# A change to a kernel

A Trainium2 kernel in Tile for eight cores. Each change is traced through the code before it is run; then its result is given, and at the end why.

## The inputs

From the reference program:

~~~python
kernel_name = 'mk_macaron_d1_jaxref_r8_4f45bb'
~~~

The reference program's inputs, by name, type and shape, before any split over the cores:

~~~text
L0_attn_x: bfloat16 [8, 1024, 128]
L0_attn_time_decay: bfloat16 [128]
L0_attn_time_first: bfloat16 [128]
L0_attn_time_mix_k: bfloat16 [1, 1, 128]
L0_attn_time_mix_v: bfloat16 [1, 1, 128]
L0_attn_time_mix_r: bfloat16 [1, 1, 128]
L0_attn_Wk: bfloat16 [128, 128]
L0_attn_Wv: bfloat16 [128, 128]
L0_attn_Wr: bfloat16 [128, 128]
L0_attn_Wo: bfloat16 [128, 128]
L0_ffn_Wq: bfloat16 [128, 512]
L0_ffn_Wkv: bfloat16 [128, 1024]
L0_ffn_Ws: bfloat16 [128, 8]
L0_ffn_Wo: bfloat16 [8, 64, 128]
L0_ffn_bo: bfloat16 [8, 128]
~~~

## The kernel

This version passes the check below.

~~~python
from concourse import bass, mybir
F32 = mybir.dt.float32
BF = mybir.dt.bfloat16
ACT = mybir.ActivationFunctionType
ALU = mybir.AluOpType
LN_S = 5.545177444479562
def input_shard_spec():
    return {"L0_attn_x": (("core_a", "core_b", "hbm"), None, None)}
class K:
    def __init__(self, tc, ins, outs, pools):
        self.tc, self.nc, self.ins, self.outs = tc, tc.nc, ins, outs
        self.const, self.work, self.big, self.psS, self.psA, self.psO = pools
        self.uid = 0
    def aux(self, shape, dtype=F32):
        self.uid += 1
        return self.psA.tile(list(shape), dtype, name="aux%d" % self.uid, tag="aux")
    def tmp(self, shape, dtype, tag, bufs=2):
        self.uid += 1
        return self.work.tile(list(shape), dtype, name="%s_%d" % (tag, self.uid), tag=tag, bufs=bufs)
    def setup(self):
        nc, ins, const = self.nc, self.ins, self.const
        P, G = "L0_attn_", "L0_ffn_"
        nc.scalar.preload_act_table_set("natural_log_exp_and_others")
        self.x0 = const.tile([128, 4, 2, 128], BF, name="x0")
        xv = ins[P + "x"][0].rearrange("(w p b) c -> p w b c", w=4, b=2)
        nc.sync.dma_start(out=self.x0[:, 0:1], in_=xv[:, 0:1])
        self.wkv = const.tile([128, 1024], BF, name="wkv")
        self.wq = const.tile([128, 512], BF, name="wq")
        self.ws = const.tile([128, 8], BF, name="ws")
        nc.scalar.dma_start(out=self.wq[:], in_=ins[G + "Wq"][:, :])
        nc.sync.dma_start(out=self.x0[:, 1:4], in_=xv[:, 1:4])
        nc.scalar.dma_start(out=self.wkv[:], in_=ins[G + "Wkv"][:, :])
        nc.sync.dma_start(out=self.ws[:], in_=ins[G + "Ws"][:, :])
        self.ident = const.tile([128, 128], BF, name="ident")
        nc.gpsimd.memset(self.ident[:], 0.0)
        nc.gpsimd.affine_select(
            out=self.ident[:], in_=self.ident[:], compare_op=ALU.not_equal, fill=1.0, base=0,
            pattern=[[-1, 128]], channel_multiplier=1)
        self.epsb = const.tile([128, 1], F32, name="epsb")
        nc.gpsimd.memset(self.epsb[:], 1e-5)
        self.tie = const.tile([128, 8, 2], F32, name="tie")
        nc.gpsimd.iota(self.tie[:], pattern=[[-1, 8], [0, 2]], base=0, channel_multiplier=0,
                       allow_small_or_imprecise_dtypes=True)
        nc.gpsimd.tensor_scalar(out=self.tie[:], in0=self.tie[:], scalar1=2.0 ** -21, scalar2=0.0, op0=ALU.mult, op1=ALU.add)
        self.ltri = const.tile([128, 128], BF, name="ltri")
        nc.gpsimd.memset(self.ltri[:], 0.0)
        nc.gpsimd.affine_select(
            out=self.ltri[:], in_=self.ltri[:], compare_op=ALU.is_ge, fill=1.0, base=0,
            pattern=[[-1, 128]], channel_multiplier=1)
        self.ones = const.tile([128, 128], BF, name="ones")
        nc.gpsimd.memset(self.ones[:], 1.0)
        self.iota2 = const.tile([128, 128, 2], BF, name="iota2")
        nc.gpsimd.iota(self.iota2[:], pattern=[[1, 128], [0, 2]], base=0, channel_multiplier=0,
                       allow_small_or_imprecise_dtypes=True)
        self.iotap = const.tile([128, 1], F32, name="iotap")
        nc.gpsimd.iota(self.iotap[:], pattern=[[0, 1]], base=0, channel_multiplier=1,
                       allow_small_or_imprecise_dtypes=True)
        self.vaug = [self.big.tile([128, 8, 8, 65], BF, name="vaug%d" % f) for f in range(2)]
        for v in self.vaug:
            nc.gpsimd.memset(v[:, :, :, 64:65], 1.0)
        self.lnsb = const.tile([128, 1], F32, name="lnsb")
        nc.gpsimd.memset(self.lnsb[:], -LN_S)
        self.xnt2 = self.big.tile([128, 1025], BF, name="xnt2")
        nc.gpsimd.memset(self.xnt2[:, 0:1], 0.0)
        self.aa = self.big.tile([128, 1025], F32, name="aa")
        self.bb = self.big.tile([128, 1025], F32, name="bb")
        nc.gpsimd.memset(self.aa[:, 0:1], 0.0)
        nc.gpsimd.memset(self.bb[:, 0:1], 0.0)
    def setup_m(self):
        nc, const = self.nc, self.const
        wT = const.tile([128, 2, 4, 128], BF, name="wT")
        for a, w in enumerate((self.wq, self.wkv)):
            pt = self.aux((128, 4, 128), BF)
            for hp in range(4):
                nc.tensor.transpose(pt[:, hp, :], w[:, hp * 128:hp * 128 + 128], self.ident[:])
            (nc.scalar.copy if a else nc.vector.tensor_copy)(wT[:, a], pt[:])
        self.M = const.tile([128, 2, 4, 128], BF, name="M")
        pm = self.psS.tile([128, 2, 4, 128], F32, name="pm", tag="S")
        for hp in range(4):
            for hb in range(2):
                s = slice(64 * hb, 64 * hb + 64)
                nc.tensor.matmul(pm[:, hb, hp, :], lhsT=wT[s, 0, hp, :], rhs=wT[s, 1, hp, :], start=True, stop=True)
        nc.scalar.copy(self.M[:], pm[:])
    def setup_late(self):
        nc, ins, const = self.nc, self.ins, self.const
        P, G = "L0_attn_", "L0_ffn_"
        self.wof = const.tile([128, 4, 128], BF, name="wof")
        nc.sync.dma_start(out=self.wof[:], in_=ins[G + "Wo"].rearrange("(a b) d e -> (b d) a e", b=2))
        boB = const.tile([16, 128], BF, name="boB")
        nc.sync.dma_start(out=boB[:], in_=ins[G + "bo"][:, :].unsqueeze(1).to_broadcast([8, 2, 128]))
        self.boblk = const.tile([16, 2, 128], BF, name="boblk")
        m2 = const.tile([16, 8, 2], F32, name="m2")
        nc.gpsimd.memset(m2[:], 0.0)
        nc.gpsimd.affine_select(
            out=m2[:], in_=m2[:], compare_op=ALU.not_equal, fill=1.0, base=0,
            pattern=[[-2, 8], [-1, 2]], channel_multiplier=1)
        sel2 = const.tile([16, 2], F32, name="sel2")
        nc.vector.tensor_reduce(out=sel2[:], in_=m2[:].rearrange("p h i -> p i h"), axis=mybir.AxisListType.X, op=ALU.add)
        for i in range(2):
            nc.gpsimd.tensor_scalar(out=self.boblk[:, i, :], in0=boB[:], scalar1=sel2[:, i:i + 1], scalar2=0.0,
                                    op0=ALU.mult, op1=ALU.add)
        def col(name, ap):
            raw = const.tile([128, 1], BF, name=name + "_b")
            nc.sync.dma_start(out=raw[:], in_=ap)
            t = const.tile([128, 1], F32, name=name)
            nc.gpsimd.tensor_copy(t[:], raw[:])
            return t
        td = col("td", ins[P + "time_decay"].rearrange("(p o) -> p o", o=1))
        self.u = col("tf", ins[P + "time_first"].rearrange("(p o) -> p o", o=1))
        mix = {n: col("mix" + n, ins[P + "time_mix_" + n].rearrange("a b (p o) -> p (a b o)", o=1)) for n in "kvr"}
        self.ew = const.tile([128, 1], F32, name="ew")
        nc.scalar.activation(self.ew[:], td[:], ACT.Exp)
        nc.scalar.activation(self.ew[:], self.ew[:], ACT.Exp, scale=-1.0)
        self.eu = const.tile([128, 1], F32, name="eu")
        nc.scalar.activation(self.eu[:], self.u[:], ACT.Exp)
        self.A, self.B = {}, {}
        pt = self.aux((128, 4, 128), BF)
        for k, (n, nm) in enumerate((("k", "Wk"), ("v", "Wv"), ("r", "Wr"), ("o", "Wo"))):
            raw = const.tile([128, 128], BF, name="raw" + n)
            nc.sync.dma_start(out=raw[:], in_=ins[P + nm][:, :])
            nc.tensor.transpose(pt[:, k, :], raw[:], self.ident[:])
        wt = const.tile([128, 4, 128], BF, name="wt")
        nc.vector.tensor_copy(wt[:], pt[:])
        self.wot = wt[:, 3, :]
        for k, n in enumerate("kvr"):
            om = const.tile([128, 1], F32, name="om" + n)
            nc.gpsimd.tensor_scalar(out=om[:], in0=mix[n][:], scalar1=-1.0, scalar2=1.0, op0=ALU.mult, op1=ALU.add)
            for d, s in ((self.A, mix[n]), (self.B, om)):
                d[n] = const.tile([128, 128], BF, name="AB%s%d" % (n, d is self.A))
                nc.gpsimd.tensor_scalar(out=d[n][:], in0=wt[:, k, :], scalar1=s[:], scalar2=0.0, op0=ALU.mult, op1=ALU.add)
    def layernorm(self, X, xn, w0, w1, engines):
        nc = self.nc
        V = nc.vector
        n = 2 * (w1 - w0)
        st = self.tmp([128, n, 6], F32, "st%d" % n)
        for k in range(n):
            V.bn_stats(st[:, k, :], X[:, w0 + k // 2, k % 2, :])
        sm, df, qq, rs, nb = (self.tmp([128, n], F32, t + str(n)) for t in ("sm", "df", "qq", "rs", "nb"))
        V.tensor_tensor(out=df[:], in0=st[:, :, 1], in1=st[:, :, 4], op=ALU.subtract)
        V.tensor_tensor(out=qq[:], in0=st[:, :, 2], in1=st[:, :, 5], op=ALU.add)
        V.tensor_tensor(out=df[:], in0=df[:], in1=df[:], op=ALU.mult)
        V.scalar_tensor_tensor(out=qq[:], in0=df[:], scalar=32.0, in1=qq[:], op0=ALU.mult, op1=ALU.add)
        nc.scalar.activation(rs[:], qq[:], ACT.Ln, bias=self.epsb[:], scale=1.0 / 128)
        nc.scalar.activation(rs[:], rs[:], ACT.Exp, scale=-0.5)
        V.tensor_tensor(out=sm[:], in0=st[:, :, 1], in1=st[:, :, 4], op=ALU.add)
        V.scalar_tensor_tensor(out=nb[:], in0=sm[:], scalar=-0.5, in1=rs[:], op0=ALU.mult, op1=ALU.mult)
        for k in range(n):
            o, i = xn[:, w0 + k // 2, k % 2, :], X[:, w0 + k // 2, k % 2, :]
            e = engines[k % len(engines)]
            if e == "A":
                nc.scalar.activation(o, i, ACT.Identity, bias=nb[:, k:k + 1], scale=rs[:, k:k + 1])
            else:
                (nc.vector if e == "V" else nc.gpsimd).tensor_scalar(
                    out=o, in0=i, scalar1=rs[:, k:k + 1], scalar2=nb[:, k:k + 1], op0=ALU.mult, op1=ALU.add)
    def transposed(self, xn, w):
        pt = self.aux((128, 2, 128), BF)
        for b in range(2):
            self.nc.tensor.transpose(pt[:, b, :], xn[:, w, b, :], self.ident[:])
        return pt
    def ffn_alloc(self, f):
        big = self.big
        s = type("F", (), {})()
        s.f = f
        s.xn = big.tile([128, 4, 2, 128], BF, name="xn%d" % f)
        s.xnT = big.tile([128, 4, 2, 128], BF, name="xnT%d" % f)
        s.v = self.vaug[f]
        s.scr = [self.nc.dram_tensor("scr%d_%d" % (f, w), [32, 128], BF) for w in range(4)]
        s.wpt, s.posB, s.wB, s.sel, s.G, s.selT, s.O = {}, {}, {}, {}, {}, {}, {}
        return s
    def ffn_tokens(self, s, w, vact):
        nc = self.nc
        V = nc.vector
        pt = self.transposed(s.xn, w)
        V.tensor_copy(s.xnT[:, w], pt[:])
        pl = self.aux((128, 2, 8))
        for b in range(2):
            nc.tensor.matmul(pl[:, b, :], lhsT=s.xnT[:, w, b, :], rhs=self.ws[:], start=True, stop=True)
        l = self.tmp([128, 8, 2], F32, "l")
        V.tensor_tensor(out=l[:], in0=pl[:].rearrange("p i h -> p h i"), in1=self.tie[:], op=ALU.add)
        top = self.tmp([128, 2, 8], F32, "top")
        for b in range(2):
            V.max(top[:, b, :], l[:, :, b])
        mask = self.tmp([128, 8, 2], BF, "mask")
        V.tensor_tensor(out=mask[:], in0=l[:], in1=top[:, :, 2].unsqueeze(1).to_broadcast([128, 8, 2]), op=ALU.is_ge)
        sg = self.tmp([128, 8, 2], F32, "sg")
        nc.scalar.activation(sg[:], l[:], ACT.Exp, scale=-1.0)
        pp = self.aux((128, 8, 2))
        nc.tensor.matmul(pp[:], lhsT=self.ltri[:], rhs=mask[:].rearrange("p h i -> p (h i)"), start=True, stop=False)
        nc.tensor.matmul(pp[:, :, 1], lhsT=self.ones[:], rhs=mask[:, :, 0], start=False, stop=True)
        wp = self.tmp([128, 2, 8, 2], BF, "wp")
        off = self.tmp([128, 8, 2], F32, "off")
        nc.gpsimd.tensor_scalar(out=off[:], in0=mask[:], scalar1=-256.0, scalar2=256.0, op0=ALU.mult, op1=ALU.add)
        V.tensor_tensor(out=wp[:, 1], in0=pp[:], in1=off[:], op=ALU.add)
        s.sel[w] = self.tmp([128, 8, 128, 2], BF, "sel", 2)
        V.tensor_tensor(
            out=s.sel[w][:], in0=self.iota2[:].unsqueeze(1).to_broadcast([128, 8, 128, 2]),
            in1=wp[:, 1].unsqueeze(2).to_broadcast([128, 8, 128, 2]), op=ALU.is_equal)
        V.tensor_scalar(out=sg[:], in0=sg[:], scalar1=1.0, scalar2=None, op0=ALU.add)
        V.reciprocal(sg[:], sg[:])
        V.scalar_tensor_tensor(out=wp[:, 0], in0=sg[:], scalar=0.5, in1=mask[:], op0=ALU.mult, op1=ALU.mult)
        pwt = self.aux((32, 128), BF)
        nc.tensor.transpose(pwt[:], wp[:].rearrange("p a h b -> p (a h b)"), self.ident[:])
        wpt = s.wpt[w] = self.tmp([32, 128], BF, "wpt", 5)
        V.tensor_copy(wpt[:], pwt[:])
        scr = s.scr[w]
        nc.sync.dma_start(out=scr[:, :], in_=wpt[:])
        s.posB[w] = self.tmp([128, 8, 256], BF, "posB", 3)
        nc.sync.dma_start(
            out=s.posB[w][:], in_=scr[16:32, :].rearrange("(o h b) t -> o h (b t)", o=1, h=8).to_broadcast([128, 8, 256]))
        s.wB[w] = self.tmp([128, 4, 256], BF, "wB", 3)
        for hb in range(2):
            nc.sync.dma_start(
                out=s.wB[w][64 * hb:64 * hb + 64],
                in_=scr[0:16, :].rearrange("(o a c b) t -> o c a (b t)", o=1, c=2, b=2)[:, hb].to_broadcast([64, 4, 256]))
        for b in range(2):
            pv = self.aux((128, 8, 64))
            nc.tensor.matmul(pv[:].rearrange("p h d -> p (h d)"), lhsT=s.xnT[:, w, b, :], rhs=self.wkv[:, 512:1024], start=True, stop=True)
            (nc.scalar.copy if vact[b] else V.tensor_copy)(s.v[:, 2 * w + b, :, 0:64], pv[:])
    def ffn_query(self, s, w):
        nc = self.nc
        xns = self.tmp([128, 8, 128], BF, "xns")
        Gs = s.G[w] = self.tmp([128, 8, 128], BF, "G")
        for a in range(2):
            px = self.aux((128, 4, 128))
            for b in range(2):
                nc.tensor.matmul(px[:], lhsT=s.xn[:, w, b, :], rhs=s.sel[w][:, 4 * a:4 * a + 4, :, b], start=(b == 0), stop=(b == 1))
            nc.vector.tensor_copy(xns[:, 4 * a:4 * a + 4], px[:])
        for a in range(2):
            pg = self.aux((128, 4, 128))
            for k in range(4):
                h = 4 * a + k
                nc.tensor.matmul(pg[:, k, :], lhsT=self.M[:, h % 2, h // 2, :], rhs=xns[:, h, :], start=True, stop=True)
            nc.scalar.copy(Gs[:, 4 * a:4 * a + 4], pg[:])
        s.selT[w] = self.tmp([128, 8, 256], BF, "selT")
        nc.vector.tensor_scalar(out=s.selT[w][:], in0=s.posB[w][:], scalar1=self.iotap[:], scalar2=None, op0=ALU.is_equal)
    def ffn_scores(self, s, w, j):
        nc = self.nc
        S = self.psS.tile([128, 2, 512], F32, name="S%d_%d_%d" % (s.f, w, j), tag="S")
        for a in range(2):
            nc.tensor.matmul(S[:, a, :], lhsT=s.xnT[:, j // 2, j % 2, :],
                             rhs=s.G[w][:, 4 * a:4 * a + 4].rearrange("p h t -> p (h t)"), start=True, stop=True)
        Pm = self.tmp([128, 8, 128], BF, "Pm", 3)
        nc.scalar.activation(Pm[:].rearrange("p (a h) t -> p a (h t)", a=2), S[:], ACT.Exp, scale=0.125)
        return Pm
    def ffn_values(self, s, w, j, Pm):
        if j == 0:
            s.O[w] = self.psO.tile([128, 2, 512], F32, name="O%d_%d" % (s.f, w), tag="O")
        for h in range(8):
            self.nc.tensor.matmul(s.O[w][:, h // 4, 65 * (h % 4):65 * (h % 4) + 65], lhsT=Pm[:, h, :], rhs=s.v[:, j, h, :],
                                  start=(j == 0 and h % 4 == 0), stop=(j == 7), skip_group_check=True)
    def ffn_finish(self, s, w, X, xout):
        nc = self.nc
        V = nc.vector
        O = s.O[w][:, :, 0:260].rearrange("p a (h d) -> p a h d", d=65)
        rc = self.tmp([128, 2, 4], F32, "rc")
        V.reciprocal(rc[:], O[:, :, :, 64])
        on = self.tmp([128, 2, 4, 64], BF, "on")
        V.tensor_tensor(out=on[:], in0=O[:, :, :, 0:64], in1=rc[:].unsqueeze(3).to_broadcast([128, 2, 4, 64]), op=ALU.mult)
        oT = self.tmp([128, 4, 256], BF, "oT")
        for a in range(2):
            pc = self.aux((128, 2, 256))
            for k in range(2):
                for hb in range(2):
                    h = 4 * a + 2 * k + hb
                    nc.tensor.matmul(pc[64 * hb:64 * hb + 64, k, :], lhsT=on[:, a, 2 * k + hb, :], rhs=s.selT[w][:, h, :], start=True, stop=True)
            V.tensor_tensor(out=oT[:, 2 * a:2 * a + 2], in0=pc[:], in1=s.wB[w][:, 2 * a:2 * a + 2], op=ALU.mult)
        py = self.aux((128, 2, 128))
        nc.tensor.matmul(py[:], lhsT=s.wpt[w][0:16, :], rhs=self.boblk[:], start=True, stop=False, skip_group_check=True)
        for b in range(2):
            for hp in range(4):
                nc.tensor.matmul(py[:, b, :], lhsT=oT[:, hp, 128 * b:128 * b + 128], rhs=self.wof[:, hp, :],
                                 start=False, stop=(hp == 3), skip_group_check=True)
        V.tensor_tensor(out=xout[:, w], in0=py[:], in1=X[:, w], op=ALU.add)
    def ffn_attention(self, s, X, xout, after):
        steps = [(w, j) for w in range(4) for j in range(8)]
        self.ffn_query(s, 0)
        Pm = {steps[0]: self.ffn_scores(s, 0, 0)}
        for k, (w, j) in enumerate(steps):
            if j == 2 and w + 1 < 4:
                self.ffn_query(s, w + 1)
            if k + 1 < len(steps):
                Pm[steps[k + 1]] = self.ffn_scores(s, *steps[k + 1])
            self.ffn_values(s, w, j, Pm.pop((w, j)))
            if j == 7:
                self.ffn_finish(s, w, X, xout)
                after(w)
    def rwkv(self, X, xn, xout, w):
        nc = self.nc
        V = nc.vector
        N = 256
        t0 = 256 * w
        xt = self.xnt2
        pt = self.transposed(xn, w)
        V.tensor_copy(xt[:, 1 + t0:1 + t0 + N].rearrange("c (p b) -> c b p", b=2), pt[:])
        pk, pr = self.aux((128, 2, N)), self.aux((128, N))
        for n, o in (("k", pk[:, 0, :]), ("v", pk[:, 1, :]), ("r", pr[:])):
            nc.tensor.matmul(o, lhsT=self.A[n][:], rhs=xt[:, 1 + t0:1 + t0 + N], start=True, stop=False)
            nc.tensor.matmul(o, lhsT=self.B[n][:], rhs=xt[:, t0:t0 + N], start=False, stop=True)
        E, Gk, er, Ev, Gv, den, num = (self.tmp([128, N], F32, t) for t in ("E", "Gk", "er", "Ev", "Gv", "den", "num"))
        nc.scalar.activation(E[:], pk[:, 0, :], ACT.Exp)
        V.tensor_tensor(out=Ev[:], in0=E[:], in1=pk[:, 1, :], op=ALU.mult)
        nc.scalar.activation(Gk[:], pk[:, 0, :], ACT.Exp, bias=self.u[:])
        nc.scalar.activation(er[:], pr[:], ACT.Exp, scale=-1.0)
        aa, bb = self.aa, self.bb
        for acc, d in ((bb, E), (aa, Ev)):
            V.tensor_tensor_scan(out=acc[:, 1 + t0:1 + t0 + N], data0=self.ew[:].to_broadcast([128, N]), data1=d[:],
                                 initial=acc[:, t0:t0 + 1] if w else 0.0, op0=ALU.mult, op1=ALU.add)
        nc.gpsimd.tensor_scalar(out=Gv[:], in0=Ev[:], scalar1=self.eu[:], scalar2=0.0, op0=ALU.mult, op1=ALU.add)
        nc.gpsimd.tensor_tensor(out=den[:], in0=Gk[:], in1=bb[:, t0:t0 + N], op=ALU.add)
        V.scalar_tensor_tensor(out=den[:], in0=er[:], scalar=1.0, in1=den[:], op0=ALU.add, op1=ALU.mult)
        nc.scalar.activation(den[:], den[:], ACT.Ln, scale=2.0 ** -8)
        nc.scalar.activation(den[:], den[:], ACT.Exp, scale=-1.0, bias=self.lnsb[:])
        nc.gpsimd.tensor_tensor(out=num[:], in0=Gv[:], in1=aa[:, t0:t0 + N], op=ALU.add)
        rw = self.tmp([128, N], BF, "rw")
        V.tensor_tensor(out=rw[:], in0=num[:], in1=den[:], op=ALU.mult)
        po = self.aux((128, 2, 128))
        rwv = rw[:].rearrange("c (p b) -> c b p", b=2)
        for b in range(2):
            nc.tensor.matmul(po[:, b, :], lhsT=rwv[:, b, :], rhs=self.wot, start=True, stop=True)
        V.tensor_tensor(out=xout[:, w], in0=po[:], in1=X[:, w], op=ALU.add)
    def run(self):
        nc, tc, big = self.nc, self.tc, self.big
        self.setup()
        shape = [128, 4, 2, 128]
        x1, x2 = big.tile(shape, F32, name="x1"), big.tile(shape, F32, name="x2")
        x3 = big.tile(shape, BF, name="x3")
        xnr = big.tile(shape, BF, name="xnr")
        f0, f1 = self.ffn_alloc(0), self.ffn_alloc(1)
        self.layernorm(self.x0, f0.xn, 0, 1, "VA")
        self.ffn_tokens(f0, 0, (1, 1))
        self.layernorm(self.x0, f0.xn, 1, 4, "VAPVAP")
        self.setup_m()
        for w in range(1, 4):
            self.ffn_tokens(f0, w, (1, 0))
        self.setup_late()
        def time_mix(w):
            self.layernorm(x1, xnr, w, w + 1, "P")
            self.rwkv(x1, xnr, x2, w)
            self.layernorm(x2, f1.xn, w, w + 1, "P")
            self.ffn_tokens(f1, w, (1, 0))
        self.ffn_attention(f0, self.x0, x1, lambda w: time_mix(w) if w < 3 else None)
        time_mix(3)
        every = big.tile([128, 4, 8, 256], BF, name="every")
        out = self.outs[0]
        with tc.collective(replica_groups=[list(range(8))], shared_outs=[every[:]], sems=4) as cc:
            def send(w):
                cc.remote_dma_broadcast_einops(every[:, w], x3[:, w].rearrange("p b c -> p (b c)"), remote_sem=cc.sems[w],
                                               repeat="R p f -> S p R f")
                cc.wait_inc(cc.sems[w], 16, acquire=[every[:, w]])
                ov = out.rearrange("r (w p b) c -> p w r (b c)", w=4, b=2)
                nc.sync.dma_start(out=ov[:, w], in_=every[:, w])
            self.ffn_attention(f1, x2, x3, send)
def kernel(tc, ins, outs):
    with (
        tc.sbuf_pool(name="const", bufs=1) as const,
        tc.sbuf_pool(name="work", bufs=1) as work,
        tc.sbuf_pool(name="big", bufs=1) as big,
        tc.psum_pool(name="psS", bufs=2) as psS,
        tc.psum_pool(name="psA", bufs=2) as psA,
        tc.psum_pool(name="psO", bufs=1) as psO,
    ):
        K(tc, ins, outs, (const, work, big, psS, psA, psO)).run()
~~~

## The check

Each version is built for the chip and then run in the instruction-level simulator with its race detector on. The run must end, and the outputs must be finite and agree with the reference within bounds. A version can fail by a data race, a semaphore race, a deadlock, NaN or inf, wrong values, a read of memory that it has not written, or a refusal by the build. The simulator fills memory that was never written with NaN and refuses most reads of bytes that still belong to an earlier tile. Tile gives a tile its slot at its first write; tiles of one tag take their slots in the order in which the code first writes them, while other ready work may be reordered; a deadlock over slots is found when the kernel is built. The race detector takes semaphore waits and drains, with what follows from them, as order. Queue order serves between TensorE's matmuls and transposes, except in the row-tile case below; on another engine it does not order a compute instruction's write after an earlier compute instruction's read, whatever the distance. It also counts as data races, when nothing orders them, two engines on one PSUM bank and 32-partition quadrant, reads included; two matmuls from different row tiles of one tiling mode into one bank and quadrant; and two Pool instructions in which different Q7 cores both read or both write the same 16 partitions, the cores being counted from each operand's start partition. A wait on an engine's compute instruction covers its earlier compute instructions. Most reads of SBUF or PSUM bytes last written under another tensor's name are refused, padding included.

## Change 1, to the kernel above

~~~diff
--- before.py
+++ after.py
@@ -11,26 +11,38 @@
         self.tc, self.nc, self.ins, self.outs = tc, tc.nc, ins, outs
         self.const, self.work, self.big, self.psS, self.psA, self.psO = pools
         self.uid = 0
+        self.now = self.act = 0.0
+        self.active = []
     def aux(self, shape, dtype=F32):
         self.uid += 1
         return self.psA.tile(list(shape), dtype, name="aux%d" % self.uid, tag="aux")
     def tmp(self, shape, dtype, tag, bufs=2):
         self.uid += 1
         return self.work.tile(list(shape), dtype, name="%s_%d" % (tag, self.uid), tag=tag, bufs=bufs)
+    def mm(self, out, **kw):
+        n = 1
+        for d in kw["rhs"].shape[1:]:
+            n *= d
+        self.now += max(n / 2100.0, 0.03)
+        self.nc.tensor.matmul(out, **kw)
+    def tp(self, *a):
+        self.now += 0.06
+        self.nc.tensor.transpose(*a)
     def setup(self):
         nc, ins, const = self.nc, self.ins, self.const
         P, G = "L0_attn_", "L0_ffn_"
-        nc.scalar.preload_act_table_set("natural_log_exp_and_others")
         self.x0 = const.tile([128, 4, 2, 128], BF, name="x0")
         xv = ins[P + "x"][0].rearrange("(w p b) c -> p w b c", w=4, b=2)
         nc.sync.dma_start(out=self.x0[:, 0:1], in_=xv[:, 0:1])
+        nc.sync.dma_start(out=self.x0[:, 1:4], in_=xv[:, 1:4])
         self.wkv = const.tile([128, 1024], BF, name="wkv")
+        nc.sync.dma_start(out=self.wkv[:, 512:1024], in_=ins[G + "Wkv"][:, 512:1024])
         self.wq = const.tile([128, 512], BF, name="wq")
         self.ws = const.tile([128, 8], BF, name="ws")
+        nc.scalar.dma_start(out=self.ws[:], in_=ins[G + "Ws"][:, :])
         nc.scalar.dma_start(out=self.wq[:], in_=ins[G + "Wq"][:, :])
-        nc.sync.dma_start(out=self.x0[:, 1:4], in_=xv[:, 1:4])
-        nc.scalar.dma_start(out=self.wkv[:], in_=ins[G + "Wkv"][:, :])
-        nc.sync.dma_start(out=self.ws[:], in_=ins[G + "Ws"][:, :])
+        nc.scalar.dma_start(out=self.wkv[:, 0:512], in_=ins[G + "Wkv"][:, 0:512])
+        nc.scalar.preload_act_table_set("natural_log_exp_and_others")
         self.ident = const.tile([128, 128], BF, name="ident")
         nc.gpsimd.memset(self.ident[:], 0.0)
         nc.gpsimd.affine_select(
@@ -70,17 +82,19 @@
         nc, const = self.nc, self.const
         wT = const.tile([128, 2, 4, 128], BF, name="wT")
         for a, w in enumerate((self.wq, self.wkv)):
-            pt = self.aux((128, 4, 128), BF)
+            pt = self.psS.tile([128, 4, 128], BF, name="pwT%d" % a, tag="S")
             for hp in range(4):
-                nc.tensor.transpose(pt[:, hp, :], w[:, hp * 128:hp * 128 + 128], self.ident[:])
-            (nc.scalar.copy if a else nc.vector.tensor_copy)(wT[:, a], pt[:])
+                self.tp(pt[:, hp, :], w[:, hp * 128:hp * 128 + 128], self.ident[:])
+            nc.scalar.copy(wT[:, a], pt[:])
+            yield 0.5
         self.M = const.tile([128, 2, 4, 128], BF, name="M")
-        pm = self.psS.tile([128, 2, 4, 128], F32, name="pm", tag="S")
-        for hp in range(4):
-            for hb in range(2):
+        for hb in range(2):
+            pm = self.psS.tile([128, 4, 128], F32, name="pm%d" % hb, tag="S")
+            for hp in range(4):
                 s = slice(64 * hb, 64 * hb + 64)
-                nc.tensor.matmul(pm[:, hb, hp, :], lhsT=wT[s, 0, hp, :], rhs=wT[s, 1, hp, :], start=True, stop=True)
-        nc.scalar.copy(self.M[:], pm[:])
+                self.mm(pm[:, hp, :], lhsT=wT[s, 0, hp, :], rhs=wT[s, 1, hp, :], start=True, stop=True)
+            nc.scalar.copy(self.M[:, hb], pm[:])
+        yield 0.5
     def setup_late(self):
         nc, ins, const = self.nc, self.ins, self.const
         P, G = "L0_attn_", "L0_ffn_"
@@ -113,12 +127,14 @@
         nc.scalar.activation(self.ew[:], self.ew[:], ACT.Exp, scale=-1.0)
         self.eu = const.tile([128, 1], F32, name="eu")
         nc.scalar.activation(self.eu[:], self.u[:], ACT.Exp)
+        yield 1.0
         self.A, self.B = {}, {}
         pt = self.aux((128, 4, 128), BF)
         for k, (n, nm) in enumerate((("k", "Wk"), ("v", "Wv"), ("r", "Wr"), ("o", "Wo"))):
             raw = const.tile([128, 128], BF, name="raw" + n)
             nc.sync.dma_start(out=raw[:], in_=ins[P + nm][:, :])
-            nc.tensor.transpose(pt[:, k, :], raw[:], self.ident[:])
+            self.tp(pt[:, k, :], raw[:], self.ident[:])
+        yield 1.0
         wt = const.tile([128, 4, 128], BF, name="wt")
         nc.vector.tensor_copy(wt[:], pt[:])
         self.wot = wt[:, 3, :]
@@ -128,6 +144,7 @@
             for d, s in ((self.A, mix[n]), (self.B, om)):
                 d[n] = const.tile([128, 128], BF, name="AB%s%d" % (n, d is self.A))
                 nc.gpsimd.tensor_scalar(out=d[n][:], in0=wt[:, k, :], scalar1=s[:], scalar2=0.0, op0=ALU.mult, op1=ALU.add)
+            yield 0.5
     def layernorm(self, X, xn, w0, w1, engines):
         nc = self.nc
         V = nc.vector
@@ -138,11 +155,12 @@
         sm, df, qq, rs, nb = (self.tmp([128, n], F32, t + str(n)) for t in ("sm", "df", "qq", "rs", "nb"))
         V.tensor_tensor(out=df[:], in0=st[:, :, 1], in1=st[:, :, 4], op=ALU.subtract)
         V.tensor_tensor(out=qq[:], in0=st[:, :, 2], in1=st[:, :, 5], op=ALU.add)
+        V.tensor_tensor(out=sm[:], in0=st[:, :, 1], in1=st[:, :, 4], op=ALU.add)
         V.tensor_tensor(out=df[:], in0=df[:], in1=df[:], op=ALU.mult)
         V.scalar_tensor_tensor(out=qq[:], in0=df[:], scalar=32.0, in1=qq[:], op0=ALU.mult, op1=ALU.add)
         nc.scalar.activation(rs[:], qq[:], ACT.Ln, bias=self.epsb[:], scale=1.0 / 128)
         nc.scalar.activation(rs[:], rs[:], ACT.Exp, scale=-0.5)
-        V.tensor_tensor(out=sm[:], in0=st[:, :, 1], in1=st[:, :, 4], op=ALU.add)
+        yield 2.4
         V.scalar_tensor_tensor(out=nb[:], in0=sm[:], scalar=-0.5, in1=rs[:], op0=ALU.mult, op1=ALU.mult)
         for k in range(n):
             o, i = xn[:, w0 + k // 2, k % 2, :], X[:, w0 + k // 2, k % 2, :]
@@ -152,10 +170,11 @@
             else:
                 (nc.vector if e == "V" else nc.gpsimd).tensor_scalar(
                     out=o, in0=i, scalar1=rs[:, k:k + 1], scalar2=nb[:, k:k + 1], op0=ALU.mult, op1=ALU.add)
+        yield 1.5 if engines == "P" else 0.9
     def transposed(self, xn, w):
         pt = self.aux((128, 2, 128), BF)
         for b in range(2):
-            self.nc.tensor.transpose(pt[:, b, :], xn[:, w, b, :], self.ident[:])
+            self.tp(pt[:, b, :], xn[:, w, b, :], self.ident[:])
         return pt
     def ffn_alloc(self, f):
         big = self.big
@@ -165,16 +184,25 @@
         s.xnT = big.tile([128, 4, 2, 128], BF, name="xnT%d" % f)
         s.v = self.vaug[f]
         s.scr = [self.nc.dram_tensor("scr%d_%d" % (f, w), [32, 128], BF) for w in range(4)]
-        s.wpt, s.posB, s.wB, s.sel, s.G, s.selT, s.O = {}, {}, {}, {}, {}, {}, {}
+        s.wpt, s.posB, s.wB, s.sel, s.G, s.selT, s.O, s.P = {}, {}, {}, {}, {}, {}, {}, {}
         return s
-    def ffn_tokens(self, s, w, vact):
+    def ffn_keys(self, s, w):
+        pt = self.transposed(s.xn, w)
+        self.nc.vector.tensor_copy(s.xnT[:, w], pt[:])
+        yield 0.7
+    def ffn_v(self, s, w, vact):
+        nc = self.nc
+        for b in range(2):
+            pv = self.aux((128, 8, 64))
+            self.mm(pv[:].rearrange("p h d -> p (h d)"), lhsT=s.xnT[:, w, b, :], rhs=self.wkv[:, 512:1024], start=True, stop=True)
+            (nc.scalar.copy if vact[b] else nc.vector.tensor_copy)(s.v[:, 2 * w + b, :, 0:64], pv[:])
+            yield 0.5
+    def ffn_gate(self, s, w):
         nc = self.nc
         V = nc.vector
-        pt = self.transposed(s.xn, w)
-        V.tensor_copy(s.xnT[:, w], pt[:])
         pl = self.aux((128, 2, 8))
         for b in range(2):
-            nc.tensor.matmul(pl[:, b, :], lhsT=s.xnT[:, w, b, :], rhs=self.ws[:], start=True, stop=True)
+            self.mm(pl[:, b, :], lhsT=s.xnT[:, w, b, :], rhs=self.ws[:], start=True, stop=True)
         l = self.tmp([128, 8, 2], F32, "l")
         V.tensor_tensor(out=l[:], in0=pl[:].rearrange("p i h -> p h i"), in1=self.tie[:], op=ALU.add)
         top = self.tmp([128, 2, 8], F32, "top")
@@ -182,71 +210,77 @@
             V.max(top[:, b, :], l[:, :, b])
         mask = self.tmp([128, 8, 2], BF, "mask")
         V.tensor_tensor(out=mask[:], in0=l[:], in1=top[:, :, 2].unsqueeze(1).to_broadcast([128, 8, 2]), op=ALU.is_ge)
+        off = self.tmp([128, 8, 2], F32, "off")
+        V.tensor_scalar(out=off[:], in0=mask[:], scalar1=-256.0, scalar2=256.0, op0=ALU.mult, op1=ALU.add)
         sg = self.tmp([128, 8, 2], F32, "sg")
         nc.scalar.activation(sg[:], l[:], ACT.Exp, scale=-1.0)
+        yield 1.4
         pp = self.aux((128, 8, 2))
-        nc.tensor.matmul(pp[:], lhsT=self.ltri[:], rhs=mask[:].rearrange("p h i -> p (h i)"), start=True, stop=False)
-        nc.tensor.matmul(pp[:, :, 1], lhsT=self.ones[:], rhs=mask[:, :, 0], start=False, stop=True)
+        self.mm(pp[:], lhsT=self.ltri[:], rhs=mask[:].rearrange("p h i -> p (h i)"), start=True, stop=False)
+        self.mm(pp[:, :, 1], lhsT=self.ones[:], rhs=mask[:, :, 0], start=False, stop=True)
         wp = self.tmp([128, 2, 8, 2], BF, "wp")
-        off = self.tmp([128, 8, 2], F32, "off")
-        nc.gpsimd.tensor_scalar(out=off[:], in0=mask[:], scalar1=-256.0, scalar2=256.0, op0=ALU.mult, op1=ALU.add)
         V.tensor_tensor(out=wp[:, 1], in0=pp[:], in1=off[:], op=ALU.add)
         s.sel[w] = self.tmp([128, 8, 128, 2], BF, "sel", 2)
-        V.tensor_tensor(
-            out=s.sel[w][:], in0=self.iota2[:].unsqueeze(1).to_broadcast([128, 8, 128, 2]),
-            in1=wp[:, 1].unsqueeze(2).to_broadcast([128, 8, 128, 2]), op=ALU.is_equal)
+        for a in range(2):
+            V.tensor_tensor(
+                out=s.sel[w][:, 4 * a:4 * a + 4], in0=self.iota2[:].unsqueeze(1).to_broadcast([128, 4, 128, 2]),
+                in1=wp[:, 1, 4 * a:4 * a + 4].unsqueeze(2).to_broadcast([128, 4, 128, 2]), op=ALU.is_equal)
+        yield 2.0
         V.tensor_scalar(out=sg[:], in0=sg[:], scalar1=1.0, scalar2=None, op0=ALU.add)
         V.reciprocal(sg[:], sg[:])
         V.scalar_tensor_tensor(out=wp[:, 0], in0=sg[:], scalar=0.5, in1=mask[:], op0=ALU.mult, op1=ALU.mult)
+        yield 0.5
         pwt = self.aux((32, 128), BF)
-        nc.tensor.transpose(pwt[:], wp[:].rearrange("p a h b -> p (a h b)"), self.ident[:])
+        self.tp(pwt[:], wp[:].rearrange("p a h b -> p (a h b)"), self.ident[:])
         wpt = s.wpt[w] = self.tmp([32, 128], BF, "wpt", 5)
         V.tensor_copy(wpt[:], pwt[:])
         scr = s.scr[w]
         nc.sync.dma_start(out=scr[:, :], in_=wpt[:])
-        s.posB[w] = self.tmp([128, 8, 256], BF, "posB", 3)
+        s.posB[w] = self.tmp([128, 8, 256], BF, "posB", 4)
         nc.sync.dma_start(
             out=s.posB[w][:], in_=scr[16:32, :].rearrange("(o h b) t -> o h (b t)", o=1, h=8).to_broadcast([128, 8, 256]))
-        s.wB[w] = self.tmp([128, 4, 256], BF, "wB", 3)
+        s.wB[w] = self.tmp([128, 4, 256], BF, "wB", 4)
         for hb in range(2):
             nc.sync.dma_start(
                 out=s.wB[w][64 * hb:64 * hb + 64],
                 in_=scr[0:16, :].rearrange("(o a c b) t -> o c a (b t)", o=1, c=2, b=2)[:, hb].to_broadcast([64, 4, 256]))
-        for b in range(2):
-            pv = self.aux((128, 8, 64))
-            nc.tensor.matmul(pv[:].rearrange("p h d -> p (h d)"), lhsT=s.xnT[:, w, b, :], rhs=self.wkv[:, 512:1024], start=True, stop=True)
-            (nc.scalar.copy if vact[b] else V.tensor_copy)(s.v[:, 2 * w + b, :, 0:64], pv[:])
+        yield 1.0
     def ffn_query(self, s, w):
         nc = self.nc
         xns = self.tmp([128, 8, 128], BF, "xns")
-        Gs = s.G[w] = self.tmp([128, 8, 128], BF, "G")
         for a in range(2):
             px = self.aux((128, 4, 128))
             for b in range(2):
-                nc.tensor.matmul(px[:], lhsT=s.xn[:, w, b, :], rhs=s.sel[w][:, 4 * a:4 * a + 4, :, b], start=(b == 0), stop=(b == 1))
+                self.mm(px[:], lhsT=s.xn[:, w, b, :], rhs=s.sel[w][:, 4 * a:4 * a + 4, :, b], start=(b == 0), stop=(b == 1))
             nc.vector.tensor_copy(xns[:, 4 * a:4 * a + 4], px[:])
+            yield 0.9
+        Gs = self.tmp([128, 8, 128], BF, "G", 3)
         for a in range(2):
             pg = self.aux((128, 4, 128))
             for k in range(4):
                 h = 4 * a + k
-                nc.tensor.matmul(pg[:, k, :], lhsT=self.M[:, h % 2, h // 2, :], rhs=xns[:, h, :], start=True, stop=True)
+                self.mm(pg[:, k, :], lhsT=self.M[:, h % 2, h // 2, :], rhs=xns[:, h, :], start=True, stop=True)
             nc.scalar.copy(Gs[:, 4 * a:4 * a + 4], pg[:])
+            yield 0.9
+        s.G[w] = Gs
+    def ffn_selT(self, s, w):
         s.selT[w] = self.tmp([128, 8, 256], BF, "selT")
-        nc.vector.tensor_scalar(out=s.selT[w][:], in0=s.posB[w][:], scalar1=self.iotap[:], scalar2=None, op0=ALU.is_equal)
+        self.nc.vector.tensor_scalar(out=s.selT[w][:], in0=s.posB[w][:], scalar1=self.iotap[:], scalar2=None, op0=ALU.is_equal)
     def ffn_scores(self, s, w, j):
         nc = self.nc
-        S = self.psS.tile([128, 2, 512], F32, name="S%d_%d_%d" % (s.f, w, j), tag="S")
+        Pm = s.P[w, j] = self.tmp([128, 8, 128], BF, "Pm", 12)
         for a in range(2):
-            nc.tensor.matmul(S[:, a, :], lhsT=s.xnT[:, j // 2, j % 2, :],
-                             rhs=s.G[w][:, 4 * a:4 * a + 4].rearrange("p h t -> p (h t)"), start=True, stop=True)
-        Pm = self.tmp([128, 8, 128], BF, "Pm", 3)
-        nc.scalar.activation(Pm[:].rearrange("p (a h) t -> p a (h t)", a=2), S[:], ACT.Exp, scale=0.125)
-        return Pm
-    def ffn_values(self, s, w, j, Pm):
+            S = self.psS.tile([128, 512], F32, name="S%d_%d_%d_%d" % (s.f, w, j, a), tag="S")
+            self.mm(S[:], lhsT=s.xnT[:, j // 2, j % 2, :], rhs=s.G[w][:, 4 * a:4 * a + 4].rearrange("p h t -> p (h t)"), start=True, stop=True)
+            nc.scalar.activation(Pm[:, 4 * a:4 * a + 4].rearrange("p h t -> p (h t)"), S[:], ACT.Exp, scale=0.125)
+        self.act = max(self.act, self.now) + 0.95
+        self.now = max(self.now, self.act - 1.4)
+    def ffn_values(self, s, w, j):
+        Pm = s.P.pop((w, j))
         if j == 0:
             s.O[w] = self.psO.tile([128, 2, 512], F32, name="O%d_%d" % (s.f, w), tag="O")
         for h in range(8):
-            self.nc.tensor.matmul(s.O[w][:, h // 4, 65 * (h % 4):65 * (h % 4) + 65], lhsT=Pm[:, h, :], rhs=s.v[:, j, h, :],
+            self.mm(s.O[w][:, h // 4, 65 * (h % 4):65 * (h % 4) + 65], lhsT=Pm[:, h, :], rhs=s.v[:, j, h, :],
                                   start=(j == 0 and h % 4 == 0), stop=(j == 7), skip_group_check=True)
     def ffn_finish(self, s, w, X, xout):
         nc = self.nc
@@ -256,68 +290,85 @@
         V.reciprocal(rc[:], O[:, :, :, 64])
         on = self.tmp([128, 2, 4, 64], BF, "on")
         V.tensor_tensor(out=on[:], in0=O[:, :, :, 0:64], in1=rc[:].unsqueeze(3).to_broadcast([128, 2, 4, 64]), op=ALU.mult)
+        yield 1.3
         oT = self.tmp([128, 4, 256], BF, "oT")
         for a in range(2):
             pc = self.aux((128, 2, 256))
             for k in range(2):
                 for hb in range(2):
                     h = 4 * a + 2 * k + hb
-                    nc.tensor.matmul(pc[64 * hb:64 * hb + 64, k, :], lhsT=on[:, a, 2 * k + hb, :], rhs=s.selT[w][:, h, :], start=True, stop=True)
+                    self.mm(pc[64 * hb:64 * hb + 64, k, :], lhsT=on[:, a, 2 * k + hb, :], rhs=s.selT[w][:, h, :], start=True, stop=True)
             V.tensor_tensor(out=oT[:, 2 * a:2 * a + 2], in0=pc[:], in1=s.wB[w][:, 2 * a:2 * a + 2], op=ALU.mult)
+        yield 1.5
         py = self.aux((128, 2, 128))
-        nc.tensor.matmul(py[:], lhsT=s.wpt[w][0:16, :], rhs=self.boblk[:], start=True, stop=False, skip_group_check=True)
+        self.mm(py[:], lhsT=s.wpt[w][0:16, :], rhs=self.boblk[:], start=True, stop=False, skip_group_check=True)
         for b in range(2):
             for hp in range(4):
-                nc.tensor.matmul(py[:, b, :], lhsT=oT[:, hp, 128 * b:128 * b + 128], rhs=self.wof[:, hp, :],
+                self.mm(py[:, b, :], lhsT=oT[:, hp, 128 * b:128 * b + 128], rhs=self.wof[:, hp, :],
                                  start=False, stop=(hp == 3), skip_group_check=True)
         V.tensor_tensor(out=xout[:, w], in0=py[:], in1=X[:, w], op=ALU.add)
-    def ffn_attention(self, s, X, xout, after):
-        steps = [(w, j) for w in range(4) for j in range(8)]
-        self.ffn_query(s, 0)
-        Pm = {steps[0]: self.ffn_scores(s, 0, 0)}
-        for k, (w, j) in enumerate(steps):
-            if j == 2 and w + 1 < 4:
-                self.ffn_query(s, w + 1)
-            if k + 1 < len(steps):
-                Pm[steps[k + 1]] = self.ffn_scores(s, *steps[k + 1])
-            self.ffn_values(s, w, j, Pm.pop((w, j)))
-            if j == 7:
-                self.ffn_finish(s, w, X, xout)
-                after(w)
+        yield 0.8
     def rwkv(self, X, xn, xout, w):
         nc = self.nc
         V = nc.vector
+        P = nc.vector if w == 3 else nc.gpsimd
         N = 256
         t0 = 256 * w
         xt = self.xnt2
         pt = self.transposed(xn, w)
         V.tensor_copy(xt[:, 1 + t0:1 + t0 + N].rearrange("c (p b) -> c b p", b=2), pt[:])
+        yield 0.8
         pk, pr = self.aux((128, 2, N)), self.aux((128, N))
         for n, o in (("k", pk[:, 0, :]), ("v", pk[:, 1, :]), ("r", pr[:])):
-            nc.tensor.matmul(o, lhsT=self.A[n][:], rhs=xt[:, 1 + t0:1 + t0 + N], start=True, stop=False)
-            nc.tensor.matmul(o, lhsT=self.B[n][:], rhs=xt[:, t0:t0 + N], start=False, stop=True)
+            self.mm(o, lhsT=self.A[n][:], rhs=xt[:, 1 + t0:1 + t0 + N], start=True, stop=False)
+            self.mm(o, lhsT=self.B[n][:], rhs=xt[:, t0:t0 + N], start=False, stop=True)
         E, Gk, er, Ev, Gv, den, num = (self.tmp([128, N], F32, t) for t in ("E", "Gk", "er", "Ev", "Gv", "den", "num"))
         nc.scalar.activation(E[:], pk[:, 0, :], ACT.Exp)
+        nc.scalar.activation(er[:], pr[:], ACT.Exp, scale=-1.0)
         V.tensor_tensor(out=Ev[:], in0=E[:], in1=pk[:, 1, :], op=ALU.mult)
-        nc.scalar.activation(Gk[:], pk[:, 0, :], ACT.Exp, bias=self.u[:])
-        nc.scalar.activation(er[:], pr[:], ACT.Exp, scale=-1.0)
+        yield 1.6
         aa, bb = self.aa, self.bb
+        P.tensor_scalar(out=Gk[:], in0=E[:], scalar1=self.eu[:], scalar2=0.0, op0=ALU.mult, op1=ALU.add)
+        P.tensor_scalar(out=Gv[:], in0=Ev[:], scalar1=self.eu[:], scalar2=0.0, op0=ALU.mult, op1=ALU.add)
         for acc, d in ((bb, E), (aa, Ev)):
             V.tensor_tensor_scan(out=acc[:, 1 + t0:1 + t0 + N], data0=self.ew[:].to_broadcast([128, N]), data1=d[:],
                                  initial=acc[:, t0:t0 + 1] if w else 0.0, op0=ALU.mult, op1=ALU.add)
-        nc.gpsimd.tensor_scalar(out=Gv[:], in0=Ev[:], scalar1=self.eu[:], scalar2=0.0, op0=ALU.mult, op1=ALU.add)
-        nc.gpsimd.tensor_tensor(out=den[:], in0=Gk[:], in1=bb[:, t0:t0 + N], op=ALU.add)
+        yield 1.4
+        P.tensor_tensor(out=den[:], in0=Gk[:], in1=bb[:, t0:t0 + N], op=ALU.add)
         V.scalar_tensor_tensor(out=den[:], in0=er[:], scalar=1.0, in1=den[:], op0=ALU.add, op1=ALU.mult)
         nc.scalar.activation(den[:], den[:], ACT.Ln, scale=2.0 ** -8)
         nc.scalar.activation(den[:], den[:], ACT.Exp, scale=-1.0, bias=self.lnsb[:])
-        nc.gpsimd.tensor_tensor(out=num[:], in0=Gv[:], in1=aa[:, t0:t0 + N], op=ALU.add)
+        P.tensor_tensor(out=num[:], in0=Gv[:], in1=aa[:, t0:t0 + N], op=ALU.add)
+        yield 2.6
         rw = self.tmp([128, N], BF, "rw")
         V.tensor_tensor(out=rw[:], in0=num[:], in1=den[:], op=ALU.mult)
+        yield 0.7
         po = self.aux((128, 2, 128))
         rwv = rw[:].rearrange("c (p b) -> c b p", b=2)
         for b in range(2):
-            nc.tensor.matmul(po[:, b, :], lhsT=rwv[:, b, :], rhs=self.wot, start=True, stop=True)
+            self.mm(po[:, b, :], lhsT=rwv[:, b, :], rhs=self.wot, start=True, stop=True)
         V.tensor_tensor(out=xout[:, w], in0=po[:], in1=X[:, w], op=ALU.add)
+        yield 0.8
+    def spawn(self, gen):
+        self.active.append([gen, self.now])
+    def step(self, e):
+        try:
+            lat = next(e[0])
+            e[1] = max(self.now, e[1]) + lat
+        except StopIteration:
+            self.active.remove(e)
+    def pump(self):
+        more = True
+        while more:
+            more = False
+            for e in list(self.active):
+                if e in self.active and e[1] <= self.now:
+                    self.step(e)
+                    more = True
+    def until(self, cond):
+        while not cond():
+            self.now = max(self.now, min(e[1] for e in self.active))
+            self.pump()
     def run(self):
         nc, tc, big = self.nc, self.tc, self.big
         self.setup()
@@ -326,37 +377,124 @@
         x3 = big.tile(shape, BF, name="x3")
         xnr = big.tile(shape, BF, name="xnr")
         f0, f1 = self.ffn_alloc(0), self.ffn_alloc(1)
-        self.layernorm(self.x0, f0.xn, 0, 1, "VA")
-        self.ffn_tokens(f0, 0, (1, 1))
-        self.layernorm(self.x0, f0.xn, 1, 4, "VAPVAP")
-        self.setup_m()
-        for w in range(1, 4):
-            self.ffn_tokens(f0, w, (1, 0))
-        self.setup_late()
-        def time_mix(w):
-            self.layernorm(x1, xnr, w, w + 1, "P")
-            self.rwkv(x1, xnr, x2, w)
-            self.layernorm(x2, f1.xn, w, w + 1, "P")
-            self.ffn_tokens(f1, w, (1, 0))
-        self.ffn_attention(f0, self.x0, x1, lambda w: time_mix(w) if w < 3 else None)
-        time_mix(3)
+        done = set()
+        def seq(*gens):
+            for g in gens:
+                yield from g
+        def mark(gen, *keys):
+            yield from gen
+            done.update(keys)
+        def need(*keys):
+            self.until(lambda: all(k in done for k in keys))
+        first = seq(self.layernorm(self.x0, f0.xn, 0, 1, "VA"), self.ffn_keys(f0, 0), mark(self.ffn_gate(f0, 0), ("g", 0, 0)))
+        sm = self.setup_m()
+        lnr = self.layernorm(self.x0, f0.xn, 1, 4, "P")
+        next(first)
+        next(first)
+        next(sm)
+        next(first)
+        next(sm)
+        next(first)
+        for _ in sm:
+            pass
+        next(lnr)
+        next(first)
+        self.now = 0.0
+        self.active.append([first, 1.0])
+        def front(w):
+            if w:
+                yield from self.ffn_keys(f0, w)
+            yield from mark(self.ffn_v(f0, w, (1, 0)), ("k", 0, w))
+        def front_gates():
+            for w in range(1, 4):
+                yield from mark(self.ffn_gate(f0, w), ("g", 0, w))
+        def fronts():
+            yield from front(0)
+            yield from lnr
+            yield from self.setup_late()
+            for w in range(1, 4):
+                yield from front(w)
+                if w == 1:
+                    self.spawn(front_gates())
+        def query(s, w):
+            while ("g", s.f, w) not in done:
+                yield 0.5
+            yield from mark(self.ffn_query(s, w), ("q", s.f, w))
+        def mix(w):
+            yield from self.ffn_finish(f0, w, self.x0, x1)
+            yield from self.layernorm(x1, xnr, w, w + 1, "VA" if w == 3 else "P")
+            yield from self.rwkv(x1, xnr, x2, w)
+            yield from self.layernorm(x2, f1.xn, w, w + 1, "VA" if w == 3 else "P")
+            yield from self.ffn_keys(f1, w)
+            yield from mark(self.ffn_v(f1, w, (1, 0)), ("k", 1, w))
+            yield from mark(self.ffn_gate(f1, w), ("g", 1, w))
         every = big.tile([128, 4, 8, 256], BF, name="every")
-        out = self.outs[0]
+        ov = self.outs[0].rearrange("r (w p b) c -> p w r (b c)", w=4, b=2)
+        def send(cc, w):
+            yield from self.ffn_finish(f1, w, x2, x3)
+            cc.remote_dma_broadcast_einops(every[:, w], x3[:, w].rearrange("p b c -> p (b c)"), remote_sem=cc.sems[w],
+                                           repeat="R p f -> S p R f")
+            cc.wait_inc(cc.sems[w], 16, acquire=[every[:, w]])
+            nc.sync.dma_start(out=ov[:, w], in_=every[:, w])
+            done.add(("s", w))
+            yield 0
+        self.pending = []
+        def values(lag, end):
+            while self.pending and self.emitted >= self.pending[0][0] + lag and self.pending[0][1:] == self.nxt[0]:
+                _, s, w, j = self.pending.pop(0)
+                self.nxt.pop(0)
+                need(("k", s.f, j // 2))
+                self.ffn_values(s, w, j)
+                if j == 4:
+                    self.ffn_selT(s, w)
+                if j == 7:
+                    self.spawn(end(w))
+                    break
+        self.emitted = 0
+        self.nxt = [(s, w, j) for s in (f0, f1) for w in range(4) for j in range(8)]
+        def scores(s, w, j, lag, end):
+            need(("q", s.f, w))
+            self.ffn_scores(s, w, j)
+            self.pending.append((self.emitted, s, w, j))
+            self.pending.sort(key=lambda p: (p[1].f, p[2], p[3]))
+            self.emitted += 1
+            values(lag, end)
+            self.pump()
+        self.spawn(query(f0, 0))
+        need(("q", 0, 0))
+        self.spawn(fronts())
+        for w in range(4):
+            for j in range(8):
+                need(*((("k", 0, j // 2),) if w == 0 else ()))
+                scores(f0, w, j, 3, mix)
+                if j == 3 and w < 3:
+                    self.spawn(query(f0, w + 1))
+                if j == 4 and w == 3:
+                    self.spawn(query(f1, 0))
         with tc.collective(replica_groups=[list(range(8))], shared_outs=[every[:]], sems=4) as cc:
-            def send(w):
-                cc.remote_dma_broadcast_einops(every[:, w], x3[:, w].rearrange("p b c -> p (b c)"), remote_sem=cc.sems[w],
-                                               repeat="R p f -> S p R f")
-                cc.wait_inc(cc.sems[w], 16, acquire=[every[:, w]])
-                ov = out.rearrange("r (w p b) c -> p w r (b c)", w=4, b=2)
-                nc.sync.dma_start(out=ov[:, w], in_=every[:, w])
-            self.ffn_attention(f1, x2, x3, send)
+            def end(w):
+                return send(cc, w)
+            order = [(w, j) for w in range(2) for j in range(6)] + [(w, j) for w in range(2) for j in (6, 7)]
+            order += [(w, j) for w in (2, 3) for j in range(8)]
+            for k, (w, j) in enumerate(order):
+                while self.pending and self.pending[0][1] is f0:
+                    values(0, mix)
+                    self.pump()
+                need(("k", 1, j // 2))
+                scores(f1, w, j, 3, end)
+                if (w, j) in ((0, 1), (1, 5), (2, 3)):
+                    self.spawn(query(f1, w + 1))
+            while self.pending:
+                values(0, end)
+                self.pump()
+            need(*[("s", w) for w in range(4)])
 def kernel(tc, ins, outs):
     with (
         tc.sbuf_pool(name="const", bufs=1) as const,
         tc.sbuf_pool(name="work", bufs=1) as work,
         tc.sbuf_pool(name="big", bufs=1) as big,
-        tc.psum_pool(name="psS", bufs=2) as psS,
-        tc.psum_pool(name="psA", bufs=2) as psA,
+        tc.psum_pool(name="psS", bufs=3) as psS,
+        tc.psum_pool(name="psA", bufs=3) as psA,
         tc.psum_pool(name="psO", bufs=1) as psO,
     ):
         K(tc, ins, outs, (const, work, big, psS, psA, psO)).run()
~~~

### Trace

1. Hunks in order.
- `__init__`, `mm`, `tp`: Python clock `now`/`act`; the same matmul and transpose calls.
- `setup`: DMA order; `wkv` loaded in two halves; table preload moved.
- `setup_m`: a generator; `pwT0/1`, `pm0/1` take tag "S".
- `setup_late`, `layernorm`: yields; `sm` computed earlier.
- `ffn_tokens` split into `ffn_keys`, `ffn_v`, `ffn_gate`; `off` on VectorE; `sel` written in two halves; posB and wB get 4 slots.
- `ffn_query`: G gets 3 slots. `ffn_selT` separated. `ffn_scores`: one-bank S, Pm gets 12 slots.
- `rwkv`: `Gk` is `E*eu`; engine P is VectorE for w=3.
- `spawn/step/pump/until`, and a new `run`.
- psS 3, psA 3.

2. PSUM size. S is 512 fp32, 2 KiB, one bank: 3 banks. aux is at most 2 KiB: 3 banks. `O [128,2,512]` fp32: 2 banks, bufs=1. Total 8 of 8, so it fits.

3. SBUF growth: posB +4 KiB, wB +2, G +2, Pm 9×2 = +18; 26 KiB. Is there room? const is about 17 KiB. big: vaug 16.3, xnt2/aa/bb 10, x1/x2 8, x3/xnr 4, xn/xnT 8, every 16, about 62 KiB. work: sel 8, posB 16, wB 8, xns 4, G 6, selT 8, Pm 24, on 2, oT 4, seven rwkv tags 14, rw and wpt 2, small tiles about 3: 99 KiB. About 178 KiB against roughly 208 KiB usable.

4. Loads. `wkv[:, 512:1024]` arrives on sync and `wkv[:, 0:512]` on scalar. `setup_m` reads columns 0 to 511, `ffn_v` reads 512 to 1023. Every byte read is written, and Tile tracks both DMAs.

5. `setup_m`. Slots: pwT0, pwT1, pm0, then pm1 reuses a freed slot. Do two row tiles meet in one bank? `s = slice(64 * hb, ...)` gives rows 0–63 into pm0 and 64–127 into pm1, two live tiles in two banks. If pm1 takes a bank used earlier, it waits for that tile's scalar copy. `nc.scalar.copy(self.M[:, hb], pm[:])` reads only the 4×128 columns written. Closed. The transposed BF tile has unit step and even runs, so each element lands at its address as the Trainium skill's PSUM page requires.

6. Start of `run` by hand. `next(first)` twice runs layernorm 0 wholly, with `nb` after `rs`. `next(sm)` makes wT half 0. `next(first)` writes xnT[0]; `next(sm)` half 1; `next(first)` runs gate to its first yield, using `ws`, `tie`. `for _ in sm` finishes M. `next(lnr)` stops at yield 2.4; `yield from lnr` later resumes there. `first` enters `active` and sets ("g",0,0). `query(f0, 0)` then runs, and `s.G[0]` is set before `mark` sets ("q",0,0). `front(0)` skips keys for w=0, whose xnT exists.

7. Does `until` loop for ever or meet an empty `active`? For f0 w=0, j=2 needs ("k",0,1): `fronts` supplies it after `lnr` and `setup_late`. ("q",0,1) needs ("g",0,1), from `front_gates`, spawned after front(1). Hence `boblk`, `wot`, `A`, `B` exist before `mix(0)`, as values j=2 need k 0 1. For f1, the first trip flushes all f0 pending values with lag 0, spawning `mix(3)`; so ("k",1,0..3) all become reachable. `query(f1, 1)` is spawned at (0,1), 2 at (1,5), 3 at (2,3), each before its scores. Closed.

8. Values order in f1. Scores go (0,0..5),(1,0..5),(0,6),(0,7),(1,6),(1,7). With indices counted from f1's start, after (1,5) pending begins with (1,0), while `nxt[0]` is (0,6): the equality stops. (0,6) has index 12, so it runs when emitted is 15, after (1,6). (0,7) runs at 16, then `break`. Live Pm: (1,0..7), (0,6), (0,7), at most 10 or 11 of 12. Slot predecessors of (2,j) are (1,0) onward, whose values are emitted at (2,0). No Pm wait depends on itself.

9. O has one slot. After j=7 `break`, `pump` steps the new `end(w)` at once, since its time equals `now`; so `rc` and `on`, the only readers of O, are written in the code before the next O. Closed. Within a bank only `h % 4 == 0` at j=0 starts; the other heads use columns whose bits are then clear, and later j accumulates. The split Pm activations follow the bank split, h 0–3 and 4–7, so neither bank's starting head needs later data than its neighbours.

10. sel has 2 slots. Gate (0,3) may write sel before query (0,1), the reader of its slot's earlier tile, appears in the code. A cycle? The blocked DVE write would have to hold back the px matmuls. Earlier aux tiles of gate (0,3) are pl, read by the add into l, pp, read by the add before sel, and pwt, fed by `wp`, which comes from pp, off, sg and mask and not from sel. So px gets an aux slot, and sel[1] is freed. If wp were tracked whole, the write of `wp[:, 0]` would follow sel's read of `wp[:, 1]`, but these are disjoint bytes. The earlier loop wrote sel[2] before query 0 with the very same chain, so that tracking is exercised. Closed.

11. Other tags. aux held across a yield: only `pt` in `setup_late`; its reader needs just the transposes, and two slots remain. pk and pr are both read (E, er, Ev) before `yield 1.6`; `Gk` no longer reads PSUM, which makes Pool legal there. G: f1's G3 takes the slot after G0, whose last score (0,7) precedes. posB/wB of f1 w follow f0 w, whose selT precedes `mix(w)` and whose finish precedes in `mix(w)`. selT(w) follows finish(w−2), whose pc matmuls do not depend on selT(w). wpt's fifth predecessor is also finished.

12. Mixes overlap: can rwkv w be emitted before w−1, reading `acc[:, t0:t0 + 1]` or `xt[:, t0]` unwritten? Mixes 0 to 2 have equal latencies and are spawned in order, so each stage keeps order. Mix 3 is shorter by 0.6 before rwkv. Mix 2 is spawned when emitted reaches index 23+3, at score (3,1); mix 3 only in the flush after (3,7). Six scores, at least 0.74 each with their values, separate them by over 4. With pump-time rounding, mix 2 is still stages ahead. Inside rwkv the latencies match. So the scan seed is written first. This was the likeliest place for an unwritten read, and it closes.

13. Arithmetic. `Gk = E*eu` equals exp(k+u). For w=3 Pool work moves to VectorE on SBUF operands. Pool instructions start at partition 0 throughout, so the cores match. `off` on VectorE has the same value.

14. Collective. `send` is spawned only inside the `with`; each w has its own `cc.sems[w]`, and `need` of all ("s", w) drains before exit. Mix 3 and gate DMAs may now fall inside the context, but Tile orders them by data. f1's last key, ("k",1,3), precedes scores (0,6), hence every send. What the unseen collective builder forbids inside is not printed; the earlier attention ran compute and DMAs there.

15. Weighing: no certain fault stands. The riskiest new access is rwkv w=3's read of column t0 of aa, bb and xnt2 under overlapped mixes, closed by the spawn distance in `values` and the flush; next is the slot wait on sel, closed by pwt's independence of sel. The forecast is a pass.

Verdict before the run: it passes the check (chance of passing: 85 in 100).

### Result

The version passed the check.

## Why change 1 passed

A near version read memory that it had not written, or went out of bounds:

~~~text
concourse.bass_interp.WorkerFailure: Worker process crashed during simulation: 1 (exit code 1), 2 (exit code 1), 3 (exit code 1), 4 (exit code 1), 5 (exit code 1), 6 (exit code 1), 7 (exit code 1), 8 (exit code 1)
Worker 1 raised RuntimeError: Attempt to read data for sbuf tensor wkv_115 (id: 7) accessed memory that's uninitialized
(The other workers' errors are in this exception's `raised`, and on stderr.)
~~~

From that version to this one:

~~~diff
--- before.py
+++ after.py
@@ -37,4 +37,5 @@
         nc.sync.dma_start(out=self.x0[:, 1:4], in_=xv[:, 1:4])
         self.wkv = const.tile([128, 1024], BF, name="wkv")
+        nc.sync.dma_start(out=self.wkv[:, 512:1024], in_=ins[G + "Wkv"][:, 512:1024])
         self.wq = const.tile([128, 512], BF, name="wq")
         self.ws = const.tile([128, 8], BF, name="ws")
@@ -98,5 +99,4 @@
         nc, ins, const = self.nc, self.ins, self.const
         P, G = "L0_attn_", "L0_ffn_"
-        nc.sync.dma_start(out=self.wkv[:, 512:1024], in_=ins[G + "Wkv"][:, 512:1024])
         self.wof = const.tile([128, 4, 128], BF, name="wof")
         nc.sync.dma_start(out=self.wof[:], in_=ins[G + "Wo"].rearrange("(a b) d e -> (b d) a e", b=2))
@@ -481,6 +481,5 @@
                     values(0, mix)
                     self.pump()
-                if j // 2 == 3:
-                    need(("k", 1, 3))
+                need(("k", 1, j // 2))
                 scores(f1, w, j, 3, end)
                 if (w, j) in ((0, 1), (1, 5), (2, 3)):
~~~

The place where the near version broke is the second half of `wkv`. The change splits one load in two: columns 0 to 511 on scalar, columns 512 to 1023 on sync. `ffn_v` multiplies by `self.wkv[:, 512:1024]`, and `fronts()` runs `yield from front(0)` before `yield from self.setup_late()`, so the first such matmul stands in the code ahead of anything `setup_late` issues.

The line that keeps this right is `nc.sync.dma_start(out=self.wkv[:, 512:1024], ...)` in `setup`, which runs before any generator. Tile orders a read after the writes traced before it; a load written later in the code is at best a write that must follow that read.

The near version has exactly that load at the head of `setup_late`, and its message names the tensor: "sbuf tensor wkv_115 ... uninitialized". The reading matmul is not named, but the code leaves only the value projection in `front(0)`: `setup_m` reads only the half that scalar loads, and every other `ffn_v` is traced after `setup_late`. That the load stood after this read accounts for the message, and moving it into `setup` removes the fault; the other differing lines, on `need(("k", 1, ...))`, concern `ffn_keys` and `ffn_v` of f1 and touch no write of `wkv`.

The deciding rule, a write must precede its first read in code order, comes from the code and the message.

The trace in hindsight. The forecast was right. Step 4 closed the real place, but only by "Every byte read is written": it did not say that the load stands before `front(0)`. Steps 6 and 7 traced the generator order, yet used it for `wot` and `boblk` and not for `wkv`. Step 14 is false, if read as a wait on the chip, in "`need` of all ("s", w) drains before exit": `need` only runs the Python generators until each `send` is traced, and `cc.wait_inc` by default executes nothing; the output DMA that reads `every[:, w]` waits for the count through `acquire=`, and all announced counts are waited for at kernel end. Step 8 miscounts: (0,6) is consumed before (1,7) is scored, so at most nine Pm tiles are live in code order during f1, and twelve scores before (2,0) stands (0,4), while (1,0) stands twelve scores before (2,2). Its conclusion stands. Step 12's spacing rests on estimates of the Python clock, not a full run of it. The pass settles the doubts over slots, the scan seed and the collective context, as far as the build and the simulator check them.

To carry over. When one load is split or setup becomes generators, place each part's load in code order against the first read of exactly those columns, since a load traced after the read cannot feed it.
